# A change to a kernel

A Trainium2 kernel in raw Bass. Each change is traced through the code before it is run; then its result is given, and at the end why.

## The inputs

From the reference program:

~~~python
kernel_name = 'mk_adj_resnorm_d2_adj_512_899bd4'
~~~

The reference program's inputs, by name, type and shape:

~~~text
x: float32 [32, 512, 512]
adj: float32 [512, 512]
L0_gnn_weight: float32 [512, 512]
L0_gnn_bias: float32 [512]
L1_gnn_w_qkv: float32 [512, 1536]
L1_gnn_w_proj: float32 [512, 512]
L1_gnn_b_proj: float32 [512]
L1_gnn_ln_gamma: float32 [512]
L1_gnn_ln_beta: float32 [512]
~~~

## The kernel

This version passes the check below. Parts that the changes do not touch are left out, as marked.

~~~python
from contextlib import ExitStack
import concourse.bass as bass
from concourse import mybir
F32 = mybir.dt.float32
F32R = mybir.dt.float32r
BF16 = mybir.dt.bfloat16
ALU = mybir.AluOpType
ACT = mybir.ActivationFunctionType
P = 128
EPS = 1e-5
MASKED = -1.0e30
def graph_layers(nc, x, adj, w0, b0, wqkv, wproj, bproj, gamma, beta, out):
    B, N, D = x.shape
    T = N // P
    HEAD = 64
    PAIRS = D // (2 * HEAD)
    SCALE = float(HEAD) ** -0.5
    assert N == 512 and D == 512 and T == 4 and PAIRS == 4
    ub_dram = nc.dram_tensor("u_beta_rows", [B, N, D], F32, kind="Internal").ap()
    uth_dram = nc.dram_tensor("ut_hi", [B, T, P, T, P], F32, kind="Internal").ap()
    utl_dram = nc.dram_tensor("ut_lo", [B, T, P, T, P], F32, kind="Internal").ap()
    def rows(m):
        return m.rearrange("(t p) d -> p t d", p=P)
    def f32(ap):
        return ap.bitcast(F32)
    with ExitStack() as whole:
        def keep(name, shape, dt):
            return whole.enter_context(nc.sbuf_tensor(name, shape, dt))
        w_hi = keep("w_hi", [P, 4, T, D], F32R)
        w_lo = keep("w_lo", [P, 4, T, D], F32R)
        mask_bias = keep("mask_bias", [P, T, N], BF16)
# ... lines 32 to 38 left out
        xt_loaded = whole.enter_context(nc.semaphore("xt_loaded"))
        psum = [whole.enter_context(nc.psum_tensor(f"bank{i}", [P, 512], F32)) for i in range(8)]
        def load_u_turned(sp, b):
            for j in range(T):
                cols = slice(j * P, (j + 1) * P)
                sp.dma_start(f32(xt_hi[:, :, cols]), uth_dram[b, j]).then_inc(xt_loaded, 16)
                sp.dma_start(f32(xt_lo[:, :, cols]), utl_dram[b, j]).then_inc(xt_loaded, 16)
        with ExitStack() as first:
            def sb(name, shape, dt):
                return first.enter_context(nc.sbuf_tensor(name, shape, dt))
            def sem(name):
                return first.enter_context(nc.semaphore(name))
# ... lines 51 to 83 left out
            W_TILES = 4 * T
            def load_w(sp, g):
                sp.dma_start(w_in[:, g % T, :], w_dram[g // T][:, g % T, :]).then_inc(w_loaded[g % T], 16)
            with nc.Block() as block:
# ... lines 88 to 114 left out
                def _(act):
                    for m in range(T):
                        act.wait_ge(adj_turned, m + 1)
                        act.activation(adjt_hi[:, m, :], psum[m][:], ACT.Copy).then_inc(adjt_hi_made, 1)
                @block.vector
                def _(dve):
# ... lines 121 to 151 left out
            with nc.Block() as block:
                @block.sync
                def _(sp):
# ... lines 155 to 159 left out
                    def store_ub(b):
                        sp.wait_ge(ub_made, b * 4 + 4)
                        sp.dma_start(rows(ub_dram[b]), ub[:]).then_inc(ub_stored, 16)
                    def load_x(b):
                        sp.wait_ge(xb_made, b * 4)
                        sp.dma_start(x_in[:], rows(x[b])).then_inc(x_loaded, 16)
                    def more_w(first):
                        for g in range(first, first + T):
                            sp.wait_ge(wlo_made, g - 3)
                            load_w(sp, g)
                    def batch(b, first=False, last=False):
                        if not last:
                            load_x(b + 1)
                        if not first:
                            store_ub(b - 1)
                            store_ut(b - 1, 2)
                            store_ut(b - 1, 3)
                        if isinstance(b, int) and b < 2:
                            more_w(4 + 8 * b)
                        if last:
                            sp.wait_ge(yz_done, b * 8 + 4)
                            for j in range(T):
                                sp.wait_ge(ut_stored[j], 32)
                            load_u_turned(sp, 0)
                        store_ut(b, 0)
                        store_ut(b, 1)
                        if isinstance(b, int) and b == 0:
                            more_w(8)
# ... lines 188 to 199 left out
                def _(pool):
# ... lines 201 to 205 left out
                    def add_b0(b, j):
                        pool.wait_ge(xlo_made, b * 4 + (j + 1))
                        if not (isinstance(b, int) and b == 0):
                            pool.wait_ge(res_made, b * 4 + (j - 3))
                        pool.tensor_tensor(xb[:, j, :], x_in[:, j, :], b0_row[:], ALU.add).then_inc(xb_made, 1)
                    def batch(b, first=False, last=False):
                        for j in range(T):
                            pool.wait_ge(eps_added, b * 4 + (j + 1))
                            pool.tensor_tensor(rstd[:, j:j + 1], var_eps[:, j:j + 1], half_neg[:], ALU.pow)\
                                .then_inc(rstd_made, 1)
                            if not last:
                                add_b0(b + 1, j)
                        for j in range(T):
                            add_beta(b, j, first)
# ... lines 220 to 228 left out
                def _(pe):
                    def y(b, j, first=False):
                        bank = yz_bank[j]
                        if not first:
                            pe.wait_ge(res_made, b * 4 + (j - 3))
                        n = 0
                        for a, c in ((x_hi, adjt_hi), (x_hi, adjt_lo), (x_lo, adjt_hi)):
                            if j == 0 and c is adjt_hi:
                                pe.wait_ge(xhi_made if a is x_hi else xlo_made, b * 4 + 4)
                            for m in range(T):
                                last = pe.matmul(bank[:], a[:, m, j * P:(j + 1) * P], c[:, m, :],
# ... lines 240 to 253 left out
                    def turn(b, j, free=True):
                        pe.wait_ge(u_made, b * 4 + (j + 1))
                        if free:
                            pe.wait_ge(utlo_made, b * 4 + (j - 1))
                        for d in range(T):
                            last = pe.transpose(turn_bank[j % 2][:, d * P:(d + 1) * P], u[:, j, d * P:(d + 1) * P],
                                                ident[:])
                        last.then_inc(u_turned, 1)
                    def batch(b, first=False):
                        y(b, 0, first)
                        if not first:
                            turn(b - 1, 2)
                        y(b, 1, first)
                        if not first:
                            turn(b - 1, 3)
                        y(b, 2, first)
                        y(b, 3, first)
                        z(b, 0)
                        z(b, 1)
                        z(b, 2)
                        turn(b, 0, free=not first)
                        z(b, 3)
                        turn(b, 1, free=not first)
# ... lines 277 to 282 left out
                def _(act):
                    def x_hi_part(b):
                        act.wait_ge(x_loaded, b * 16 + 16)
                        for m in range(T):
                            act.activation(x_hi[:, m, :], x_in[:, m, :], ACT.Copy).then_inc(xhi_made, 1)
                    def y_hi_part(b, j):
                        act.wait_ge(yz_done, b * 8 + (j + 1))
                        act.activation(yt_hi[:, j, :], yz_bank[j][:], ACT.Copy).then_inc(yhi_made, 1)
                    def normalise(b, j):
                        act.wait_ge(shift_made, b * 4 + (j + 1))
                        act.activation(u[:, j, :], res[:, j % 2, :], ACT.Identity, bias=shift[:, j:j + 1],
                                       scale=rstd[:, j:j + 1]).then_inc(u_made, 1)
# ... lines 295 to 301 left out
                    def w0_hi_part():
                        act.wait_ge(w0_loaded, 16)
                        for m in range(T):
                            act.activation(w0_hi[:, m, :], w0_in[:, m, :], ACT.Copy).then_inc(w0hi_made, 1)
                    def w_hi_part(b, g):
                        if isinstance(b, int) and b < 2:
                            g += 8 * b
                            act.wait_ge(w_loaded[g % T], 16 * (g // T + 1))
                            act.activation(w_hi[:, g // T, g % T, :], w_in[:, g % T, :], ACT.Copy)\
                                .then_inc(whi_made, 1)
                    def batch(b, first=False, last=False):
                        for j in range(T):
                            y_hi_part(b, j)
                            w_hi_part(b, j)
                            if not first and j < 2:
                                ut_hi_part(b - 1, j + 2)
                        if not last:
                            x_hi_part(b + 1)
                        if not first:
                            act.wait_ge(ub_made, b * 4)
                            act.wait_ge(u_turned, b * 4)
                        normalise(b, 0)
                        w_hi_part(b, 4)
                        normalise(b, 1)
                        ut_hi_part(b, 0)
                        w_hi_part(b, 5)
                        normalise(b, 2)
                        ut_hi_part(b, 1)
                        w_hi_part(b, 6)
                        normalise(b, 3)
                        w_hi_part(b, 7)
# ... lines 333 to 342 left out
                def _(dve):
                    def x_lo_part(b, m):
                        dve.wait_ge(xhi_made, b * 4 + (m + 1))
                        dve.tensor_tensor(x_lo[:, m, :], x_in[:, m, :], f32(x_hi[:, m, :]), ALU.subtract)\
                            .then_inc(xlo_made, 1)
                    def y_lo_part(b, j):
                        dve.wait_ge(yhi_made, b * 4 + (j + 1))
                        dve.tensor_tensor(yt_lo[:, j, :], yz_bank[j][:], f32(yt_hi[:, j, :]), ALU.subtract)\
                            .then_inc(ylo_made, 1)
# ... lines 352 to 366 left out
                    def row_shift(b, j):
                        dve.wait_ge(rstd_made, b * 4 + (j + 1))
                        dve.tensor_scalar(shift[:, j:j + 1], mean_var[:, j, 0:1], rstd[:, j:j + 1], -1.0,
                                          ALU.mult, ALU.mult).then_inc(shift_made, 1)
# ... lines 371 to 380 left out
                    def w_lo_part(b, g):
                        if isinstance(b, int) and b < 2:
                            g += 8 * b
                            dve.wait_ge(whi_made, g + 1)
                            dve.tensor_tensor(w_lo[:, g // T, g % T, :], w_in[:, g % T, :],
                                              f32(w_hi[:, g // T, g % T, :]), ALU.subtract).then_inc(wlo_made, 1)
                    def batch(b, first=False, last=False):
                        for j in range(T):
                            y_lo_part(b, j)
                            w_lo_part(b, j)
                            if not first and j < 2:
                                ut_lo_part(b - 1, j + 2)
                        if not last:
                            x_lo_part(b + 1, 0)
                            x_lo_part(b + 1, 1)
                        row_stats(b, 0, free=not first)
                        if not last:
                            x_lo_part(b + 1, 2)
                        row_shift(b, 0)
                        row_stats(b, 1, free=not first)
                        if not last:
                            x_lo_part(b + 1, 3)
                        row_shift(b, 1)
                        w_lo_part(b, 4)
                        row_stats(b, 2)
                        ut_lo_part(b, 0)
                        row_shift(b, 2)
                        w_lo_part(b, 5)
                        row_stats(b, 3)
                        ut_lo_part(b, 1)
                        row_shift(b, 3)
                        w_lo_part(b, 6)
                        w_lo_part(b, 7)
# ... lines 414 to 423 left out
        with ExitStack() as second:
            def sb(name, shape, dt):
                return second.enter_context(nc.sbuf_tensor(name, shape, dt))
            def sem(name):
                return second.enter_context(nc.semaphore(name))
            q_hi = sb("q_hi", [P, PAIRS, N], F32R)
            q_lo = sb("q_lo", [P, PAIRS, N], F32R)
            k_hi = sb("k_hi", [P, PAIRS, N], F32R)
            k_lo = sb("k_lo", [P, PAIRS, N], F32R)
            v = sb("v", [P, T, 2 * PAIRS, 2, HEAD], F32R)
            probs = sb("probs", [P, 2, 2, N], F32)
            pt_hi = sb("pt_hi", [P, 2, T, N], F32R)
            pt_lo = sb("pt_lo", [P, 2, T, N], F32R)
            ot_hi = sb("ot_hi", [P, PAIRS, N], F32R)
            ot_lo = sb("ot_lo", [P, PAIRS, N], F32R)
            ot = sb("ot", [P, N], F32)
            o = sb("o", [P, T, D], F32)
            t = sb("t", [P, D], F32)
            ub = sb("ub_row", [P, D], F32)
            bias_row = sb("bias_row", [P, 4, 2], F32)
            sums = sb("sums", [P, 4, 2], F32)
            inv_sums = sb("inv_sums", [P, 4, 2], F32)
            stats = sb("o_stats", [P, T, 2, 6], F32)
            mean_var = sb("o_mean_var", [P, T, 2, 2], F32)
            var_eps = sb("o_var_eps", [P, T, 2], F32)
            rstd = sb("o_rstd", [P, T, 2], F32)
            shift = sb("o_shift", [P, T], F32)
            s_bank, t_bank, o_bank, g_bank = psum[0:2], psum[2:4], psum[4:6], psum[6:8]
            STEPS = PAIRS * T
            STRIP = 32
            scores_made = sem("scores_made")
            max_found = sem("max_found")
            exp_made = sem("exp_made")
            inv_made = sem("inv_made")
            probs_made = sem("probs_made")
            probs_turned = sem("probs_turned")
            pthi_made = sem("pthi_made")
            ptlo_made = sem("ptlo_made")
            pv_done = sem("pv_done")
            ot_half = sem("ot_half")
            ot_summed = sem("ot_summed")
            othi_made = sem("othi_made")
            otlo_made = sem("otlo_made")
# ... lines 467 to 470 left out
            vhi_made = sem("vhi_made")
            vlo_made = sem("vlo_made")
            proj_done = sem("proj_done")
            o_made = sem("o_made")
# ... lines 475 to 478 left out
            shift_made = sem("o_shift_made")
            gamma_done = sem("gamma_done")
            o_added = sem("o_added")
            u_loaded = sem("u_loaded")
            last_u_loaded = sem("last_u_loaded")
            u_added = sem("u_added")
            y_made = sem("y_made")
            y_stored = sem("y_stored")
            O_STEP = [4, 5, 6, 7]
            LN_STEP = [7, 9, 11, 13]
            assert LN_STEP[-1] + 2 < STEPS
            def rows_of(b, n):
                if isinstance(b, int) and b == B:
                    return probs[:, n // 2, n % 2, :], f32(xt_lo[:, n, :])
                return t[:], ub[:]
            def row_at(k, steps):
                return steps.index(k) if k in steps else None
            def output_at(b, k, j):
                if j == 2 and k == 6:
                    return None
                if k % T == j or (j == 2 and k == 7):
                    return (b - 1, PAIRS - 1) if k < T else (b, k // T - 1)
                return None
            with nc.Block() as block:
                @block.sync
                def _(sp):
                    def load_xt(b):
                        sp.wait_ge(v_done, b * 4)
                        load_u_turned(sp, b)
                    def load_ub(b, n, loaded=u_loaded):
                        sp.dma_start(rows_of(b, n)[1], ub_dram[b - 1, n * P:(n + 1) * P, :]).then_inc(loaded, 16)
                    def finish(b, last=False):
                        for n in range(T):
                            sp.wait_ge(y_made, b * 4 + (n - 3))
                            if not last and not (isinstance(b, int) and b == B - 1 and n == T - 1):
                                load_ub(b + (n + 1) // T, (n + 1) % T)
                            sp.dma_start(out[b - 1, n * P:(n + 1) * P, :], o[:, n, :]).then_inc(y_stored, 16)
# ... lines 516 to 527 left out
                def _(pool):
                    def normalise(b, k):
                        pool.wait_ge(inv_made, b * STEPS + (k + 1))
                        strip, rest = slice(0, STRIP), slice(STRIP, N)
                        pool.tensor_tensor(probs[:, k % 2, 0, strip], probs[:, k % 2, 0, strip],
                                           inv_sums[:, k % 4, 0:1].to_broadcast((P, STRIP)), ALU.mult)
                        for a, cols in ((0, rest), (1, slice(0, N))):
                            pool.tensor_scalar(probs[:, k % 2, a, cols], probs[:, k % 2, a, cols],
                                               inv_sums[:, k % 4, a:a + 1], 0.0, ALU.mult, ALU.add)\
                                .then_inc(probs_made, 1)
                    def power(b, n, i):
                        pool.wait_ge(eps_added[i], b * 4 + (n - 3))
                        pool.tensor_tensor(rstd[:, n, i:i + 1], var_eps[:, n, i:i + 1], half_neg[:], ALU.pow)\
                            .then_inc(rstd_made[i], 1)
                    def add_ub(b, n):
                        if isinstance(b, int) and b == B:
                            pool.wait_ge(last_u_loaded, 64)
                        else:
                            pool.wait_ge(u_loaded, b * 64 + 16 * (n - 3))
                        pool.wait_ge(o_added, b * 4 + (n - 3))
                        t_row, ub_row = rows_of(b, n)
                        pool.tensor_tensor(t_row, t_row, ub_row, ALU.add).then_inc(u_added, 1)
                    def batch(b, last_part=True, more=True):
                        for k in range(STEPS):
                            if last_part and row_at(k - 2, LN_STEP) is not None:
                                power(b, row_at(k - 2, LN_STEP), 1)
                            if k + 1 < STEPS or more:
                                normalise(b, k + 1)
                            if last_part and row_at(k - 1, LN_STEP) is not None:
                                add_ub(b, row_at(k - 1, LN_STEP))
                            if last_part and row_at(k, O_STEP) is not None:
                                power(b, row_at(k, O_STEP), 0)
                    normalise(0, 0)
                    batch(0, last_part=False)
                    with pool.Fori(1, B - 1, 1) as b:
                        batch(b)
                    batch(B - 1, more=False)
                    for i in range(T + 3):
                        if i < T:
                            power(B, i, 0)
                        if 0 <= i - 1 < T:
                            add_ub(B, i - 1)
                        if 0 <= i - 2 < T:
                            power(B, i - 2, 1)
                @block.tensor
                def _(pe):
                    def scores(b, k):
                        pair, n = k // T % PAIRS, k % T
                        if n == 0:
                            pe.wait_ge(qklo_made, (b + k // STEPS) * 8 + (2 * pair + 2))
                        parts = ((q_hi, k_hi), (q_hi, k_lo), (q_lo, k_hi))
                        for a in range(2):
                            if not (isinstance(b, int) and b * STEPS + k == 0):
                                pe.wait_ge(max_found, b * 32 + (2 * k + a - 1))
                        for i, (l, r) in enumerate(parts):
                            for a in range(2):
                                h = slice(a * HEAD, (a + 1) * HEAD)
                                last = pe.matmul(s_bank[a][:], l[h, pair, n * P:(n + 1) * P], r[h, pair, :],
                                                 start=i == 0, stop=i == 2)
                                if i == 2:
                                    last.then_inc(scores_made, 1)
                    def turn(b, k):
                        for a in range(2):
                            pe.wait_ge(probs_made, b * 32 + (2 * k + a + 1))
                            if not (isinstance(b, int) and b * STEPS + k == 0):
                                pe.wait_ge(ptlo_made, b * 32 + (2 * k + a - 1))
                            for m in range(T):
                                last = pe.transpose(t_bank[a][:, m * P:(m + 1) * P],
                                                    probs[:, k % 2, a, m * P:(m + 1) * P], ident[:])
                            last.then_inc(probs_turned, 1)
                    def attend_v(b, p):
                        for a in range(2):
                            pe.wait_ge(ptlo_made, b * 32 + (8 * p + 7 + a))
                            if a == 0:
                                if p == 0:
                                    pe.wait_ge(vlo_made, b * 4 + 4)
                                if not (isinstance(b, int) and b * PAIRS + p == 0):
                                    pe.wait_ge(ot_summed, b * 8 + 2 * p)
                            for m in range(T):
                                w = v[:, m, 2 * p + a, :, :].rearrange("p s d -> p (s d)")
                                pe.matmul(o_bank[a][:], w, pt_hi[:, a, m, :], start=m == 0, stop=False)
                                last = pe.matmul(o_bank[a][:], w, pt_lo[:, a, m, :], start=False, stop=m == T - 1)
                            last.then_inc(pv_done, 1)
                    def qk_matmuls(b, first, count, begin=False):
                        for g in range(first, first + count):
                            i, (m, s) = g // 12, divmod(g % 12, 3)
                            if g == 0:
                                pe.wait_ge(xt_loaded, b * 128 + 128)
                            if g % 12 == 0:
                                if i >= 2:
                                    pe.wait_ge(qklo_made, b * 8 + (i - 1))
                                elif not begin and isinstance(b, int) and b == 1:
                                    pe.wait_ge(vlo_made, 3 + i)
                                elif not begin:
                                    pe.wait_ge(o_made, b * 4 + (i - 5))
                            pair, w = i // 2, i % 2
                            a, c = ((w_hi, xt_hi), (w_hi, xt_lo), (w_lo, xt_hi))[s]
                            last = pe.matmul(g_bank[i % 2][:], a[:, w, m, pair * P:(pair + 1) * P], c[:, m, :],
                                             start=g % 12 == 0, stop=g % 12 == 11)
                            if g % 12 == 11:
                                last.then_inc(qk_done, 1)
                    def v_matmuls(b, first, count):
                        for g in range(first, first + count):
                            n, (m, s) = g // 12, divmod(g % 12, 3)
                            if g % 12 == 0:
                                if n < 2:
                                    pe.wait_ge(qklo_made, b * 8 + (7 + n))
                                else:
                                    pe.wait_ge(vlo_made, b * 4 + (n - 1))
                            a, c = ((xt_hi, w_hi), (xt_hi, w_lo), (xt_lo, w_hi))[s]
                            last = pe.matmul(g_bank[n % 2][:], a[:, m, n * P:(n + 1) * P], c[:, 2, m, :],
                                             start=g % 12 == 0, stop=g % 12 == 11)
                            if g % 12 == 11:
                                last.then_inc(v_done, 1)
                    def project(b, first, count):
                        for g in range(first, first + count):
                            n, (p, s) = g // 12, divmod(g % 12, 3)
                            if g % 12 == 0:
                                if n >= 2:
                                    pe.wait_ge(o_made, b * 4 + (n - 5))
                                elif isinstance(b, int) and b == B:
                                    pe.wait_ge(o_made, 4 * (B - 1) + n - 1)
                                else:
                                    pe.wait_ge(vlo_made, b * 4 + (3 + n))
                            if n == 0 and s == 0 and p >= PAIRS - 2:
                                pe.wait_ge(otlo_made, b * 4 + (p - 3))
                            a, c = ((ot_hi, w_hi), (ot_hi, w_lo), (ot_lo, w_hi))[s]
                            last = pe.matmul(g_bank[n % 2][:], a[:, p, n * P:(n + 1) * P], c[:, 3, p, :],
                                             start=g % 12 == 0, stop=g % 12 == 11)
                            if g % 12 == 11:
                                last.then_inc(proj_done, 1)
                    def batch(b, last_part=True, more=True):
                        for k in range(STEPS):
                            turn(b, k)
                            if k + 2 < STEPS or more:
                                scores(b, k + 2)
                            group, part = divmod(k, T)
                            if part == T - 1:
                                attend_v(b, group)
                            elif group == 0:
                                v_matmuls(b, 16 * part, 16)
                            elif group == 1 and last_part:
                                project(b, 16 * part, 16)
                            elif group >= 2 and more:
                                qk_matmuls(b + 1, 48 * (group - 2) + 16 * part, 16)
                    qk_matmuls(0, 0, 96, begin=True)
                    scores(0, 0)
                    scores(0, 1)
                    batch(0, last_part=False)
                    with pe.Fori(1, B - 1, 1) as b:
                        batch(b)
                    batch(B - 1, more=False)
                    project(B, 0, 48)
                @block.scalar
                def _(act):
                    def exponent(b, k):
                        for a in range(2):
                            act.wait_ge(max_found, b * 32 + (2 * k + a + 1))
                            act.activation(probs[:, k % 2, a, :], probs[:, k % 2, a, :], ACT.Exp,
                                           bias=bias_row[:, k % 4, a:a + 1], scale=-1.0,
                                           accum_out=sums[:, k % 4, a:a + 1]).then_inc(exp_made, 1)
                    def pt_hi_part(b, k):
                        n = k % T
                        for a in range(2):
                            act.wait_ge(probs_turned, b * 32 + (2 * k + a + 1))
                            act.activation(pt_hi[:, a, :, n * P:(n + 1) * P],
                                           t_bank[a][:].rearrange("p (m n) -> p m n", m=T), ACT.Copy)\
                                .then_inc(pthi_made, 1)
                    def qk_hi_part(b, i):
                        act.wait_ge(qk_done, b * 8 + (i + 1))
                        act.activation((q_hi, k_hi)[i % 2][:, i // 2, :], g_bank[i % 2][:], ACT.Copy)\
                            .then_inc(qkhi_made, 1)
                    def v_hi_part(b, n):
                        act.wait_ge(v_done, b * 4 + (n + 1))
                        act.activation(v[:, n, :, 0, :], g_bank[n % 2][:].rearrange("p (h d) -> p h d", d=HEAD),
                                       ACT.Copy).then_inc(vhi_made, 1)
                    def ot_halves(b, p):
                        act.wait_ge(pv_done, b * 8 + (2 * p + 1))
                        if not (isinstance(b, int) and b * PAIRS + p == 0):
                            act.wait_ge(otlo_made, b * 4 + p)
                        act.activation(ot[0:HEAD, :], o_bank[0][HEAD:P, :], ACT.Copy).then_inc(ot_half, 1)
                        act.wait_ge(pv_done, b * 8 + (2 * p + 2))
                        act.activation(ot[HEAD:P, :], o_bank[1][0:HEAD, :], ACT.Copy).then_inc(ot_half, 1)
                    def ot_hi_part(b, p):
                        act.wait_ge(ot_summed, b * 8 + (2 * p + 2))
                        if p == 0 and not (isinstance(b, int) and b == 0):
                            act.wait_ge(proj_done, b * 4)
                        act.activation(ot_hi[:, p, :], ot[:], ACT.Copy).then_inc(othi_made, 1)
                    def result(b, n):
                        act.wait_ge(shift_made, b * 4 + (n - 3))
                        act.activation(o[:, n, :], rows_of(b, n)[0], ACT.Identity, bias=shift[:, n:n + 1],
                                       scale=rstd[:, n, 1:2]).then_inc(y_made, 1)
                    def unit_hi(b, k, i, more):
                        if k // T == 0:
                            v_hi_part(b, i)
                        elif k // T >= 2 and more:
                            qk_hi_part(b + 1, (k // T - 2) * 4 + i)
                    def batch(b, last_part=True, more=True):
                        for k in range(STEPS):
                            if k == 3:
                                unit_hi(b, k, 3, more)
                            pt_hi_part(b, k)
                            if k % T == 3 and k > 3:
                                unit_hi(b, k, 3, more)
                            if last_part and row_at(k - 2, LN_STEP) is not None:
                                result(b, row_at(k - 2, LN_STEP))
                            for j, stage_of in ((0, ot_halves), (2, ot_hi_part)):
                                if output_at(b, k, j) and (last_part or k >= T):
                                    stage_of(*output_at(b, k, j))
                            if k + 2 < STEPS or more:
                                exponent(b, k + 2)
                            if k % T < 3:
                                unit_hi(b, k, k % T, more)
                    for i in range(2 * PAIRS):
                        qk_hi_part(0, i)
                    exponent(0, 0)
                    exponent(0, 1)
                    batch(0, last_part=False)
                    with act.Fori(1, B - 1, 1) as b:
                        batch(b)
                    batch(B - 1, more=False)
                    ot_halves(B - 1, PAIRS - 1)
                    ot_hi_part(B - 1, PAIRS - 1)
                    for n in range(T):
                        result(B, n)
                @block.vector
                def _(dve):
                    def masked_max(b, k, waited=False):
                        if not waited:
                            dve.wait_ge(scores_made, b * 32 + (2 * k + 2))
                        for a in range(2):
                            dve.tensor_tensor_reduce(probs[:, k % 2, a, :], s_bank[a][:], mask_bias[:, k % T, :],
                                                     -SCALE, 3.0e38, ALU.add, ALU.min,
                                                     bias_row[:, k % 4, a:a + 1]).then_inc(max_found, 1)
                    def inverse(b, k):
                        dve.wait_ge(exp_made, b * 32 + (2 * k + 2))
                        dve.reciprocal(inv_sums[:, k % 4, :], sums[:, k % 4, :]).then_inc(inv_made, 1)
                    def pt_lo_part(b, k, scores_too):
                        cols = slice(k % T * P, (k % T + 1) * P)
                        for a in range(2):
                            dve.wait_ge(pthi_made, b * 32 + (2 * k + a + 1))
                            if a == 1 and scores_too:
                                dve.wait_ge(scores_made, b * 32 + (2 * k + 6))
                            dve.tensor_tensor(pt_lo[:, a, :, cols], t_bank[a][:].rearrange("p (m n) -> p m n", m=T),
                                              f32(pt_hi[:, a, :, cols]), ALU.subtract).then_inc(ptlo_made, 1)
                    def qk_lo_part(b, i):
                        dve.wait_ge(qkhi_made, b * 8 + (i + 1))
                        hi, lo = ((q_hi, q_lo), (k_hi, k_lo))[i % 2]
                        dve.tensor_tensor(lo[:, i // 2, :], g_bank[i % 2][:], f32(hi[:, i // 2, :]), ALU.subtract)\
                            .then_inc(qklo_made, 1)
                    def v_lo_part(b, n):
                        dve.wait_ge(vhi_made, b * 4 + (n + 1))
                        dve.tensor_tensor(v[:, n, :, 1, :], g_bank[n % 2][:].rearrange("p (h d) -> p h d", d=HEAD),
                                          f32(v[:, n, :, 0, :]), ALU.subtract).then_inc(vlo_made, 1)
                    def ot_sum(b, p):
                        for a in range(2):
                            dve.wait_ge(ot_half, b * 8 + (2 * p + a + 1))
                            h = slice(a * HEAD, (a + 1) * HEAD)
                            dve.tensor_tensor(ot[h, :], o_bank[a][h, :], ot[h, :], ALU.add).then_inc(ot_summed, 1)
                    def ot_lo_part(b, p):
                        dve.wait_ge(othi_made, b * 4 + (p + 1))
                        dve.tensor_tensor(ot_lo[:, p, :], ot[:], f32(ot_hi[:, p, :]), ALU.subtract)\
                            .then_inc(otlo_made, 1)
# ... lines 791 to 798 left out
                    def row_shift(b, n):
                        dve.wait_ge(rstd_made[1], b * 4 + (n - 3))
                        dve.tensor_scalar(shift[:, n:n + 1], mean_var[:, n, 1, 0:1], rstd[:, n, 1:2], -1.0,
                                          ALU.mult, ALU.mult).then_inc(shift_made, 1)
                    def add_bproj(b, n):
                        dve.wait_ge(proj_done, b * 4 + (n - 3))
                        if n == 0 and not (isinstance(b, int) and b == 1):
                            dve.wait_ge(y_stored, b * 64 - 64)
                        dve.tensor_tensor(o[:, n, :], g_bank[n % 2][:], bproj_row[:], ALU.add).then_inc(o_made, 1)
                    def first_statistics(b, n):
                        dve.wait_ge(o_made, b * 4 + (n - 3))
                        statistics(b, n, 0, o[:, n, :])
                    def add_layernorm(b, n):
                        t_row = rows_of(b, n)[0]
                        if not (isinstance(b, int) and (b == B or (b == 1 and n == 0))):
                            dve.wait_ge(y_made, b * 4 + (n - 4))
                        dve.scalar_tensor_tensor(out=t_row, in0=o[:, n, :], scalar=mean_var[:, n, 0, 0:1],
                                                 in1=gamma_row[:], op0=ALU.subtract, op1=ALU.mult)\
                            .then_inc(gamma_done, 1)
                        dve.wait_ge(rstd_made[0], b * 4 + (n - 3))
                        dve.wait_ge(gamma_done, b * 4 + (n - 3))
                        dve.scalar_tensor_tensor(out=t_row, in0=t_row, scalar=rstd[:, n, 0:1], in1=o[:, n, :],
                                                 op0=ALU.mult, op1=ALU.add).then_inc(o_added, 1)
                    def last_statistics(b, n):
                        dve.wait_ge(u_added, b * 4 + (n - 3))
                        statistics(b, n, 1, rows_of(b, n)[0])
                    def unit_lo(b, k, i, more):
                        if k // T == 0:
                            v_lo_part(b, i)
                        elif k // T >= 2 and more:
                            qk_lo_part(b + 1, (k // T - 2) * 4 + i)
                    def batch(b, last_part=True, more=True):
                        for k in range(STEPS):
                            ahead = k + 2 < STEPS or more
                            if k + 1 < STEPS or more:
                                inverse(b, k + 1)
                            if k % T in (1, 2):
                                unit_lo(b, k, k % T - 1, more)
                            elif k == 3:
                                unit_lo(b, k, 3, more)
                            if last_part and k == O_STEP[3]:
                                add_bproj(b, 3)
                            pt_lo_part(b, k, ahead)
                            if last_part and row_at(k - 2, LN_STEP) is not None:
                                row_shift(b, row_at(k - 2, LN_STEP))
                            if ahead:
                                masked_max(b, k + 2, waited=True)
                            for j, stage_of in ((1, ot_sum), (2, ot_lo_part)):
                                if output_at(b, k, j) and (last_part or k >= T):
                                    stage_of(*output_at(b, k, j))
                            if last_part and row_at(k, O_STEP) is not None:
                                if k != O_STEP[3]:
                                    add_bproj(b, row_at(k, O_STEP))
                                first_statistics(b, row_at(k, O_STEP))
                            if last_part and row_at(k - 1, LN_STEP) is not None:
                                last_statistics(b, row_at(k - 1, LN_STEP))
                            if last_part and row_at(k, LN_STEP) is not None:
                                add_layernorm(b, row_at(k, LN_STEP))
                            if k % T == 2 or (k % T == 3 and k > 3):
                                unit_lo(b, k, k % T, more)
                    for i in range(2 * PAIRS):
                        qk_lo_part(0, i)
                    masked_max(0, 0)
                    masked_max(0, 1)
                    inverse(0, 0)
                    batch(0, last_part=False)
                    batch(1)
                    with dve.Fori(2, B - 1, 1) as b:
                        batch(b)
                    batch(B - 1, more=False)
                    ot_sum(B - 1, PAIRS - 1)
                    ot_lo_part(B - 1, PAIRS - 1)
                    for i in range(T + 3):
                        if i < T:
                            add_bproj(B, i)
                            first_statistics(B, i)
                        if 0 <= i - 1 < T:
                            add_layernorm(B, i - 1)
                        if 0 <= i - 2 < T:
                            last_statistics(B, i - 2)
                        if 0 <= i - 3 < T:
                            row_shift(B, i - 3)
_INS = ["x", "adj", "L0_gnn_weight", "L0_gnn_bias", "L1_gnn_w_qkv", "L1_gnn_w_proj", "L1_gnn_b_proj",
        "L1_gnn_ln_gamma", "L1_gnn_ln_beta"]
def kernel(**inputs):
# ... lines 884 to 886 left out
    from concourse.bass_utils import run_bass_kernel_spmd as _run
    nc = _bacc.Bacc("TRN2", target_bir_lowering=False, num_devices=1)
    arrays, args = {}, []
    for name in _INS:
        a = _np.ascontiguousarray(inputs[name])
        arrays[f"in_{name}_dram"] = a
        args.append(nc.dram_tensor(f"in_{name}_dram", a.shape, _mybir.dt.from_np(a.dtype), kind="ExternalInput").ap())
    shape = arrays["in_x_dram"].shape
    out = nc.dram_tensor("out_0_dram", shape, _mybir.dt.float32, kind="ExternalOutput").ap()
# ... lines 896 to 899 left out
~~~

## The check

Each version is built for the chip and then run in the instruction-level simulator with its race detector on. The run must end, and the outputs must be finite and agree with the reference within bounds. A version can fail by a data race, a semaphore race, a deadlock, NaN or inf, wrong values, a read of memory that it has not written, or a refusal by the build. The simulator fills memory that was never written with NaN and refuses most reads of bytes that still belong to an earlier tile.

## Change 1, to the kernel above

~~~diff
--- before.py
+++ after.py
@@ -448,7 +448,8 @@
             var_eps = sb("o_var_eps", [P, T, 2], F32)
             rstd = sb("o_rstd", [P, T, 2], F32)
             shift = sb("o_shift", [P, T], F32)
-            s_bank, t_bank, o_bank, g_bank = psum[0:2], psum[2:4], psum[4:6], psum[6:8]
+            s_bank, t_bank, g_bank = (psum[0:2], psum[2:4]), psum[4:6], psum[6:8]
+            o_bank = t_bank
             STEPS = PAIRS * T
             STRIP = 32
             scores_made = sem("scores_made")
@@ -485,7 +486,10 @@
             y_made = sem("y_made")
             y_stored = sem("y_stored")
             O_STEP = [4, 5, 6, 7]
-            LN_STEP = [7, 9, 11, 13]
+            LN_STEP = [6, 8, 10, 12]
+            FILL = [12, 18, 12, 6]
+            BEFORE = [sum(FILL[:n]) for n in range(T)]
+            assert sum(FILL) == 48
             assert LN_STEP[-1] + 2 < STEPS
             def rows_of(b, n):
                 if isinstance(b, int) and b == B:
@@ -493,10 +497,10 @@
                 return t[:], ub[:]
             def row_at(k, steps):
                 return steps.index(k) if k in steps else None
-            def output_at(b, k, j):
-                if j == 2 and k == 6:
-                    return None
-                if k % T == j or (j == 2 and k == 7):
+            def output_at(b, k):
+                if k == T - 1 + T:
+                    return (b, 0)
+                if k % T == 1 and k != 1 + T:
                     return (b - 1, PAIRS - 1) if k < T else (b, k // T - 1)
                 return None
             with nc.Block() as block:
@@ -551,13 +555,14 @@
                         for k in range(STEPS):
                             if last_part and row_at(k - 2, LN_STEP) is not None:
                                 power(b, row_at(k - 2, LN_STEP), 1)
-                            if k + 1 < STEPS or more:
-                                normalise(b, k + 1)
                             if last_part and row_at(k - 1, LN_STEP) is not None:
                                 add_ub(b, row_at(k - 1, LN_STEP))
                             if last_part and row_at(k, O_STEP) is not None:
                                 power(b, row_at(k, O_STEP), 0)
+                            if k + 2 < STEPS or more:
+                                normalise(b, k + 2)
                     normalise(0, 0)
+                    normalise(0, 1)
                     batch(0, last_part=False)
                     with pool.Fori(1, B - 1, 1) as b:
                         batch(b)
@@ -577,37 +582,40 @@
                             pe.wait_ge(qklo_made, (b + k // STEPS) * 8 + (2 * pair + 2))
                         parts = ((q_hi, k_hi), (q_hi, k_lo), (q_lo, k_hi))
                         for a in range(2):
-                            if not (isinstance(b, int) and b * STEPS + k == 0):
-                                pe.wait_ge(max_found, b * 32 + (2 * k + a - 1))
+                            if not (isinstance(b, int) and b * STEPS + k < 2):
+                                pe.wait_ge(max_found, b * 32 + (2 * k + a - 3))
                         for i, (l, r) in enumerate(parts):
                             for a in range(2):
                                 h = slice(a * HEAD, (a + 1) * HEAD)
-                                last = pe.matmul(s_bank[a][:], l[h, pair, n * P:(n + 1) * P], r[h, pair, :],
+                                last = pe.matmul(s_bank[k % 2][a][:], l[h, pair, n * P:(n + 1) * P], r[h, pair, :],
                                                  start=i == 0, stop=i == 2)
                                 if i == 2:
                                     last.then_inc(scores_made, 1)
                     def turn(b, k):
                         for a in range(2):
                             pe.wait_ge(probs_made, b * 32 + (2 * k + a + 1))
-                            if not (isinstance(b, int) and b * STEPS + k == 0):
+                            if k % T:
                                 pe.wait_ge(ptlo_made, b * 32 + (2 * k + a - 1))
+                            elif not (isinstance(b, int) and b * STEPS + k == 0):
+                                pe.wait_ge(ot_summed, b * 8 + (k // 2 + a - 1))
                             for m in range(T):
                                 last = pe.transpose(t_bank[a][:, m * P:(m + 1) * P],
                                                     probs[:, k % 2, a, m * P:(m + 1) * P], ident[:])
                             last.then_inc(probs_turned, 1)
                     def attend_v(b, p):
-                        for a in range(2):
-                            pe.wait_ge(ptlo_made, b * 32 + (8 * p + 7 + a))
-                            if a == 0:
+                        for keys in ((0, 1, 2), (3,)):
+                            for a in range(2):
+                                if 0 in keys:
+                                    pe.wait_ge(ptlo_made, b * 32 + (8 * p + 7 + a))
                                 if p == 0:
-                                    pe.wait_ge(vlo_made, b * 4 + 4)
-                                if not (isinstance(b, int) and b * PAIRS + p == 0):
-                                    pe.wait_ge(ot_summed, b * 8 + 2 * p)
-                            for m in range(T):
-                                w = v[:, m, 2 * p + a, :, :].rearrange("p s d -> p (s d)")
-                                pe.matmul(o_bank[a][:], w, pt_hi[:, a, m, :], start=m == 0, stop=False)
-                                last = pe.matmul(o_bank[a][:], w, pt_lo[:, a, m, :], start=False, stop=m == T - 1)
-                            last.then_inc(pv_done, 1)
+                                    pe.wait_ge(vlo_made, b * 4 + keys[-1] + 1)
+                                for m in keys:
+                                    w = v[:, m, 2 * p + a, :, :].rearrange("p s d -> p (s d)")
+                                    pe.matmul(o_bank[a][:], w, pt_hi[:, a, m, :], start=m == 0, stop=False)
+                                    last = pe.matmul(o_bank[a][:], w, pt_lo[:, a, m, :], start=False,
+                                                     stop=m == T - 1)
+                                if 3 in keys:
+                                    last.then_inc(pv_done, 1)
                     def qk_matmuls(b, first, count, begin=False):
                         for g in range(first, first + count):
                             i, (m, s) = g // 12, divmod(g % 12, 3)
@@ -658,18 +666,19 @@
                                 last.then_inc(proj_done, 1)
                     def batch(b, last_part=True, more=True):
                         for k in range(STEPS):
+                            group, part = divmod(k, T)
+                            if k % 2 == 0 and (k + 2 < STEPS or more):
+                                scores(b, k + 2)
+                                scores(b, k + 3)
                             turn(b, k)
-                            if k + 2 < STEPS or more:
-                                scores(b, k + 2)
-                            group, part = divmod(k, T)
+                            if group == 0:
+                                v_matmuls(b, BEFORE[part], FILL[part])
+                            elif group == 1 and last_part:
+                                project(b, BEFORE[part], FILL[part])
+                            elif group >= 2 and more:
+                                qk_matmuls(b + 1, 48 * (group - 2) + BEFORE[part], FILL[part])
                             if part == T - 1:
                                 attend_v(b, group)
-                            elif group == 0:
-                                v_matmuls(b, 16 * part, 16)
-                            elif group == 1 and last_part:
-                                project(b, 16 * part, 16)
-                            elif group >= 2 and more:
-                                qk_matmuls(b + 1, 48 * (group - 2) + 16 * part, 16)
                     qk_matmuls(0, 0, 96, begin=True)
                     scores(0, 0)
                     scores(0, 1)
@@ -724,20 +733,16 @@
                             qk_hi_part(b + 1, (k // T - 2) * 4 + i)
                     def batch(b, last_part=True, more=True):
                         for k in range(STEPS):
-                            if k == 3:
-                                unit_hi(b, k, 3, more)
                             pt_hi_part(b, k)
-                            if k % T == 3 and k > 3:
-                                unit_hi(b, k, 3, more)
                             if last_part and row_at(k - 2, LN_STEP) is not None:
                                 result(b, row_at(k - 2, LN_STEP))
-                            for j, stage_of in ((0, ot_halves), (2, ot_hi_part)):
-                                if output_at(b, k, j) and (last_part or k >= T):
-                                    stage_of(*output_at(b, k, j))
                             if k + 2 < STEPS or more:
                                 exponent(b, k + 2)
-                            if k % T < 3:
-                                unit_hi(b, k, k % T, more)
+                            unit_hi(b, k, k % T, more)
+                            if output_at(b, k) and (last_part or k >= T):
+                                ot_hi_part(*output_at(b, k))
+                            if k % T == T - 1:
+                                ot_halves(b, k // T)
                     for i in range(2 * PAIRS):
                         qk_hi_part(0, i)
                     exponent(0, 0)
@@ -746,7 +751,6 @@
                     with act.Fori(1, B - 1, 1) as b:
                         batch(b)
                     batch(B - 1, more=False)
-                    ot_halves(B - 1, PAIRS - 1)
                     ot_hi_part(B - 1, PAIRS - 1)
                     for n in range(T):
                         result(B, n)
@@ -756,7 +760,7 @@
                         if not waited:
                             dve.wait_ge(scores_made, b * 32 + (2 * k + 2))
                         for a in range(2):
-                            dve.tensor_tensor_reduce(probs[:, k % 2, a, :], s_bank[a][:], mask_bias[:, k % T, :],
+                            dve.tensor_tensor_reduce(probs[:, k % 2, a, :], s_bank[k % 2][a][:], mask_bias[:, k % T, :],
                                                      -SCALE, 3.0e38, ALU.add, ALU.min,
                                                      bias_row[:, k % 4, a:a + 1]).then_inc(max_found, 1)
                     def inverse(b, k):
@@ -830,43 +834,39 @@
                     def batch(b, last_part=True, more=True):
                         for k in range(STEPS):
                             ahead = k + 2 < STEPS or more
-                            if k + 1 < STEPS or more:
-                                inverse(b, k + 1)
-                            if k % T in (1, 2):
+                            if k % T:
                                 unit_lo(b, k, k % T - 1, more)
-                            elif k == 3:
-                                unit_lo(b, k, 3, more)
-                            if last_part and k == O_STEP[3]:
-                                add_bproj(b, 3)
                             pt_lo_part(b, k, ahead)
                             if last_part and row_at(k - 2, LN_STEP) is not None:
                                 row_shift(b, row_at(k - 2, LN_STEP))
                             if ahead:
                                 masked_max(b, k + 2, waited=True)
-                            for j, stage_of in ((1, ot_sum), (2, ot_lo_part)):
-                                if output_at(b, k, j) and (last_part or k >= T):
-                                    stage_of(*output_at(b, k, j))
-                            if last_part and row_at(k, O_STEP) is not None:
-                                if k != O_STEP[3]:
-                                    add_bproj(b, row_at(k, O_STEP))
-                                first_statistics(b, row_at(k, O_STEP))
                             if last_part and row_at(k - 1, LN_STEP) is not None:
                                 last_statistics(b, row_at(k - 1, LN_STEP))
+                            if last_part and row_at(k, O_STEP) is not None:
+                                add_bproj(b, row_at(k, O_STEP))
+                                first_statistics(b, row_at(k, O_STEP))
                             if last_part and row_at(k, LN_STEP) is not None:
                                 add_layernorm(b, row_at(k, LN_STEP))
-                            if k % T == 2 or (k % T == 3 and k > 3):
-                                unit_lo(b, k, k % T, more)
+                            if k % T == T - 1:
+                                unit_lo(b, k, T - 1, more)
+                            if ahead:
+                                inverse(b, k + 2)
+                            if output_at(b, k) and (last_part or k >= T):
+                                ot_lo_part(*output_at(b, k))
+                            if k % T == T - 1:
+                                ot_sum(b, k // T)
                     for i in range(2 * PAIRS):
                         qk_lo_part(0, i)
                     masked_max(0, 0)
                     masked_max(0, 1)
                     inverse(0, 0)
+                    inverse(0, 1)
                     batch(0, last_part=False)
                     batch(1)
                     with dve.Fori(2, B - 1, 1) as b:
                         batch(b)
                     batch(B - 1, more=False)
-                    ot_sum(B - 1, PAIRS - 1)
                     ot_lo_part(B - 1, PAIRS - 1)
                     for i in range(T + 3):
                         if i < T:
~~~

### Trace

1. The diff, in order.
 - Banks: `s_bank` becomes two pairs, psum[0:2] and psum[2:4]. `t_bank` is psum[4:6], and `o_bank` is the same two banks.
 - `LN_STEP` moves to 6, 8, 10, 12. `FILL`/`BEFORE` give 12, 18, 12, 6 at offsets 0, 12, 30, 42.
 - `output_at` yields (b,0) at k=7, (b-1,3) at k=1, (b,1) at k=9 and (b,2) at k=13.
 - Pool: `normalise` runs two steps ahead and last in the step.
 - PE: `scores` waits on the max two steps back. `turn` waits `ot_summed` when k%T==0. `attend_v` is split by keys and loses its `ot_summed` wait. Scores are issued in pairs, and fillers come before `attend_v`.
 - ACT and DVE: stages are reordered, `ot_halves` and `ot_sum` sit at k%T==3, and `inverse` runs two ahead.

2. Can `scores` overwrite a score bank still being read? `scores(b,k)` waits `max_found` at 32b+2k+a-3, which is exactly head a of step k-2, the last user of `s_bank[k % 2][a]`. For k=2 the values are 1 and 2; for k=17 they are 31 and 32. Steps 0 and 1 of b=0 have no earlier user in this block. The interleaved heads write different banks, so the two row tiles never share one. Closed.

3. Does issuing scores in pairs create a cycle? At even k, PE needs max(k) and max(k+1). DVE makes them at steps k-2 and k-1, after `pt_lo_part(k-1)`, whose `scores_made` wait of 2(k-1)+6=2k+4 is scores k+1, issued at PE step k-2. At k=14, `scores(b,17)` has n=1, and `scores(b,16)` needs `qklo_made` 8(b+1)+2. Units 0 and 1 finish at DVE steps 9 and 10. No cycle here.

4. The shared t/o banks. `attend_v` head a waits `ptlo_made` 8p+7+a, which is pt_lo of step 4p+3 for that head; it follows ACT's copy through `pthi_made`. So both readers of the transposes are finished before the first matmul with `start=m == 0`. The heads alternate between banks, and nothing else starts in either bank between m=2 and m=3. The Trainium skill says a `first_mm` clears the bits of its own bank only, so the split sum survives.

5. And the way back, o to t? At k=4, `turn` waits `ot_summed` 8b+1+a, which is p=0, head a. At k=0 it is 8b-1+a, which is the previous batch's p=3. `ot_sum` waits `ot_half` 2p+a+1, so ACT has read the other half of `o_bank[a]` first. Engines never meet in one bank: when DVE reads bank 0, ACT is on bank 1, and PE rewrites bank 0 only after its count. That also replaces the wait removed from `attend_v`, since `turn(4p)` has already passed both heads.

6. The single `ot` buffer. `ot_halves(b,p)` waits `otlo_made` 4b+p. DVE runs ot_lo(b,0) at k=7 just before ot_sum(b,1), and ot_lo(b,1) at k=9 before ot_sum(b,2) at k=11. ACT orders ot_hi(b,0) before ot_halves(b,1) at k=7. The cycle candidate, DVE waiting on ACT at k=7, runs ot_hi, ot_lo, ot_halves, ot_sum; every link precedes its consumer. In batch 0, k=1 is guarded by `last_part or k >= T`; the tail performs ot_hi and ot_lo for p=3 after the loop has done its halves and sum.

7. Fillers and `g_bank`.
 - V: unit 2 starts at g=24 (step 1) and waits `vlo_made` 4b+1, the first unit of DVE step 1. Unit 3 starts at g=36 (step 2), waiting 4b+2, the first unit of DVE step 2. The hi parts come from ACT steps 0 and 1.
 - Projection: n=2 at step 5 needs o_made of n=0 (DVE step 4); n=3 at step 6 needs n=1 (DVE step 5). `add_bproj` n=3 at DVE step 7 needs the last six matmuls, now issued before `attend_v(b,1)`.
 - QK: i=4 at step 12 waits three qk_lo units, done by step 11; i=7 ends at step 15. Pair 3 of q/k is overwritten by units 6 and 7, whose `qk_done` follows scores 12 to 15, issued at steps 10 and 12.

8. `attend_v` p=0 waits `vlo_made` 4b+3 and then 4b+4. V's fourth tile finishes in DVE step 3 after `masked_max(5)`, whose scores were issued at PE step 2. ACT's unit 3 follows exponent(5), and its matmuls precede `attend_v`. The order is satisfiable, and key tile 3 is waited for.

9. The probs ring. `masked_max(k+2)` writes `probs[k % 2]` after both pthi waits of step k, hence after PE's transposes. `inverse(k+2)` reuses slot (k+2)%4, whose prior reader normalise(k-2) precedes probs_made(k) on Pool. `sums` and `bias_row` reuse has the same four-step distance. The prologue supplies inverse and normalise for 0 and 1; the final batch stops both at k+2<STEPS.

10. Could the earlier `LN_STEP` block Pool against DVE? At step 6, Pool's power(2,0) needs first_statistics(2), before add_layernorm(0); normalise(8) needs inverse(8) at the end of DVE step 6. At step 7, add_ub(0) feeds last_statistics(0). At step 8, power(0,1), row_shift(0), result(0), then add_layernorm(1), whose y_made wait is 4b-3. Row 3 ends at step 14. The single `t` row is rewritten only after the preceding result.

11. At k=7, last_statistics(0) now runs before first_statistics(3). Could a shared count inside `statistics` notice? That body is left out. The tail of the passing code uses the same order (i=3 would be the next first statistics after last_statistics(0) at i=2), and `eps_added[i]` and `rstd_made[i]` are separate per kind, so the printed lines show no order dependence.

12. `project` reads ot_hi/ot_lo pairs 0 and 1 without a direct wait. Pair 1 is finished at DVE step 9, and PE passes ptlo counts from step 10 at turn(11), ordering it. Pairs 2 and 3 keep their otlo waits. `ot_hi_part(b,0)` still waits `proj_done` 4b.

13. Forecast: no fault found. The riskiest new access is the transposes into banks still holding attention output; `pe.wait_ge(ot_summed, b * 8 + (k // 2 + a - 1))` closes it with the exact count per head. A residue of doubt remains over the unprinted statistics lines. The expected result is a pass.

Verdict before the run: it passes the check (chance of passing: 88 in 100).

### Result

The version passed the check. It also gave the right result on a Trainium2 chip.

## Why change 1 passed

A near version deadlocked:

~~~text
DeadlockException: Deadlock detected!
simulate(): machine quiescent with 18 timeline(s) still parked — deadlock:
  Core 0: PL waits for DVE, DVE waits for PL.
  The program has branches, so an instruction said to be still to come may never run.
  Core 0: PL is stuck at I-1583 (TensorTensor, kernel.py:536): inv_made (Sem143) is 25 and must be >= 26. DVE I-4798 (Rec
~~~

From that version to this one:

~~~diff
--- before.py
+++ after.py
@@ -556,10 +556,10 @@
                             if last_part and row_at(k - 2, LN_STEP) is not None:
                                 power(b, row_at(k - 2, LN_STEP), 1)
-                            if k + 2 < STEPS or more:
-                                normalise(b, k + 2)
                             if last_part and row_at(k - 1, LN_STEP) is not None:
                                 add_ub(b, row_at(k - 1, LN_STEP))
                             if last_part and row_at(k, O_STEP) is not None:
                                 power(b, row_at(k, O_STEP), 0)
+                            if k + 2 < STEPS or more:
+                                normalise(b, k + 2)
                     normalise(0, 0)
                     normalise(0, 1)
~~~

The tightest place is step 7 of `batch`, where Pool and DVE each need something from the other. DVE runs `last_statistics(b, 0)`, which waits on `u_added`, and only later `inverse(b, 9)`. Pool owes `add_ub(b, 0)`, which raises `u_added`, and `normalise(b, 9)`, which waits `inv_made`. Pool must therefore do `add_ub` first, as the passing order does: `normalise(b, k + 2)` is the last call of Pool's step.

The near version called `normalise(b, k + 2)` before `add_ub`. Its message fits batch 1: `normalise(1, 9)` waits for 16 + 9 + 1 = 26, and 25 is the count after `inverse(1, 8)`, the last call of step 6 that raises it. Pool stops at its first `tensor_tensor` in `normalise`. DVE, likely at `last_statistics(1, 0)`, waits for `u_added` 1, which lies behind that instruction. The text on DVE is cut off at "Rec", presumably the `reciprocal` of `inverse` that is still to come.

Batch 0 cannot show it, because `last_part=False` skips `add_ub` and `last_statistics`.

The rule comes from the code: each queue issues in program order, and the two orders must agree on the exchanged counts. The message confirms the Pool side.

The trace in hindsight. The forecast was right. Step 10 decided it: it asked whether the earlier `LN_STEP` could block Pool against DVE, placed `inverse(8)` at the end of DVE step 6, and noted "At step 7, add_ub(0) feeds last_statistics(0)". It did not state that `normalise(9)` must follow `add_ub(0)` on Pool, so the closing order was left implicit. The recounted numbers hold, among them 31 and 32 for `scores(b, 17)`, 8b+1+a at k=4, and `y_made` 4b-3. Step 11 rested on the left-out `statistics`; the pass settles that doubt for the simulator, and the chip result agrees. Step 13's choice of the shared banks is sound, but the near version failed elsewhere.

To carry over. When one engine's work is moved a step ahead and another engine returns results inside the same step, list each engine's waits in program order and confirm that the increment the other engine needs first is not queued behind a wait on that engine's later instruction.
